# A change to a kernel

A Trainium2 kernel in Tile for eight cores. Each change is traced through the code before it is run; then its result is given, and at the end why.

## The inputs

From the reference program:

~~~python
kernel_name = 'mk_seq_postln_d2_jaxref_r8_7d7fcf'
~~~

The reference program's inputs, by name, type and shape, before any split over the cores:

~~~text
L0_attn_x: bfloat16 [8, 256, 128]
L0_attn_Wq: bfloat16 [128, 128]
L0_attn_bq: bfloat16 [128]
L0_attn_Wk: bfloat16 [128, 128]
L0_attn_bk: bfloat16 [128]
L0_attn_Wv: bfloat16 [128, 128]
L0_attn_bv: bfloat16 [128]
L0_attn_Wo: bfloat16 [128, 128]
L0_attn_bo: bfloat16 [128]
L0_ffn_Ws: bfloat16 [128, 8]
L0_ffn_bs: bfloat16 [8]
L0_ffn_W1: bfloat16 [8, 128, 512]
L0_ffn_b1: bfloat16 [8, 512]
L0_ffn_W2: bfloat16 [8, 512, 128]
L0_ffn_b2: bfloat16 [8, 128]
L1_attn_Wq: bfloat16 [128, 128]
L1_attn_bq: bfloat16 [128]
L1_attn_Wl: bfloat16 [128, 32]
L1_attn_bl: bfloat16 [32]
L1_attn_Wk: bfloat16 [32, 128]
L1_attn_bk: bfloat16 [128]
L1_attn_Wv: bfloat16 [32, 128]
L1_attn_bv: bfloat16 [128]
L1_attn_Wo: bfloat16 [128, 128]
L1_attn_bo: bfloat16 [128]
L1_ffn_keys: bfloat16 [16, 128]
L1_ffn_w1: bfloat16 [16, 512, 128]
L1_ffn_b1: bfloat16 [16, 512]
L1_ffn_w2: bfloat16 [16, 128, 512]
L1_ffn_b2: bfloat16 [16, 128]
L1_ffn_rw: bfloat16 [16, 128]
L1_ffn_rb: bfloat16 [16]
~~~

## The kernel

This version passes the check below.

~~~python
import contextlib
import numpy as np
import ml_dtypes
import concourse.bass as bass
from concourse import mybir
from concourse.masks import make_identity
F32 = mybir.dt.float32
BF = mybir.dt.bfloat16
F16 = mybir.dt.float16
I32 = mybir.dt.int32
AF = mybir.ActivationFunctionType
OP = mybir.AluOpType
AX = mybir.AxisListType
ET = mybir.EngineType
NH, HD, D, T2, P = 16, 8, 128, 2, 128
E0, E1, F = 8, 16, 512
NITER, NC_ = 4, 32
SC = float(1.0 / np.sqrt(8.0))
ALL8 = [list(range(8))]
def input_shard_spec():
    ax = ("core_a", "core_b", "hbm")
    return {
        "L0_attn_x": (ax, None, None),
        "L1_ffn_w1": (ax, None, None),
        "L1_ffn_w2": (ax, None, None),
        "L1_ffn_b1": (ax, None),
    }
def _tables():
    ident = np.eye(P, dtype=np.float32)
    pos = np.arange(256, dtype=np.float32).reshape(P, T2)
    inv = 1.0 / 10000.0 ** (np.arange(0, HD, 2, dtype=np.float32) / HD)
    fr = pos[:, :, None] * inv[None, None, :]
    emb = np.concatenate([fr, fr], -1)
    cosT = np.tile(np.cos(emb).transpose(2, 1, 0), (NH, 1, 1)).reshape(P, 256)
    sinT = np.tile(np.sin(emb).transpose(2, 1, 0), (NH, 1, 1)).reshape(P, 256)
    ct = np.concatenate([cosT, sinT], 1).astype(np.float32)
    pp = np.arange(P)
    frac = ((pp % NC_ + 1) / (NC_ + 1.0)).astype(np.float32)[:, None]
    e8 = (pp % 32 == 8).astype(np.float32)[:, None]
    cf = np.concatenate([frac, e8, ident], 1).astype(np.float32)
    selc = (pp[:, None] % NC_ == np.arange(NC_)[None, :]).astype(np.float16)
    sp = np.zeros((P, 2, 4, P), np.float32)
    for h in range(NH):
        gg, j = h // 4, h % 4
        for d in range(HD):
            sp[8 * h + d, 0, gg, 32 * j + d] = 1.0
            if d < 4:
                sp[8 * h + d + 4, 1, gg, 32 * j + d] = -1.0
            else:
                sp[8 * h + d - 4, 1, gg, 32 * j + d] = 1.0
    cs = sp.reshape(P, 1024).astype(ml_dtypes.bfloat16)
    return cf, ct, selc, ident.astype(ml_dtypes.bfloat16), cs
def kernel(tc, ins, outs):
    nc = tc.nc
    v, s, g, pe, sy = nc.vector, nc.scalar, nc.gpsimd, nc.tensor, nc.sync
    cf_np, ct_np, ch_np, cb_np, cs_np = _tables()
    cfd = nc.inline_tensor(cf_np, name="cft")
    ctd = nc.inline_tensor(ct_np, name="ctt")
    chd = nc.inline_tensor(ch_np, name="cht")
    cbd = nc.inline_tensor(cb_np, name="cbt")
    csd = nc.inline_tensor(cs_np, name="cst")
    out = outs[0]
    EXPLN = "natural_log_exp_and_others"
    st = contextlib.ExitStack()
    with st:
        cp = st.enter_context(tc.sbuf_pool(name="const", bufs=1))
        wk = st.enter_context(tc.sbuf_pool(name="work", bufs=1))
        st.enter_context(tc.manual_schedule(engines={ET.PE, ET.Activation, ET.DVE, ET.Pool}))
        s.preload_act_table_set(EXPLN)
        xt = cp.tile([P, T2, D], BF, name="xt")
        wn = cp.tile([P, 4, D], BF, name="wn")
        cb = cp.tile([P, 128], BF, name="cb")
        cs = cp.tile([P, 8, 128], BF, name="cs")
        ct = cp.tile([P, 2, 256], F32, name="ct")
        cf = cp.tile([P, cf_np.shape[1]], F32, name="cf")
        brow = cp.tile([1, 5, D], BF, name="brow")
        W1 = cp.tile([P, E0, F], BF, name="W1")
        W1b = cp.tile([P, E0, F], BF, name="W1b")
        W2 = cp.tile([P, E0, 4, D], BF, name="W2")
        chh = cp.tile([P, NC_], F16, name="chh")
        ws0 = cp.tile([P, 2, E0], BF, name="ws0")
        b20 = cp.tile([E0, D], BF, name="b20")
        w1n = cp.tile([P, 2, 4, D], BF, name="w1n")
        w2n = cp.tile([P, 2, F], BF, name="w2n")
        b1T1 = cp.tile([P, 2, 4], BF, name="b1T1")
        wq1 = cp.tile([P, 2, D], BF, name="wq1")
        wl1 = cp.tile([P, 2, 32], BF, name="wl1")
        for t_ in (ws0, wq1, wl1):
            v.memset(t_[:, 1], 0.0)
        wkv = cp.tile([33, 2, D], BF, name="wkv")
        wo1 = cp.tile([P, D], BF, name="wo1")
        keys = cp.tile([E1, D], BF, name="keys")
        rw = cp.tile([E1, D], BF, name="rw")
        rb = cp.tile([E1, 1], BF, name="rb")
        b21 = cp.tile([E1, D], BF, name="b21")
        sy.dma_start(out=xt[:], in_=ins["L0_attn_x"][0].rearrange("(p t) d -> p t d", t=2))
        s.dma_start(out=wn[:, 0, :], in_=ins["L0_attn_Wq"][:, :])
        sy.dma_start(out=wn[:, 1, :], in_=ins["L0_attn_Wk"][:, :])
        s.dma_start(out=wn[:, 2, :], in_=ins["L0_attn_Wv"][:, :])
        sy.dma_start(out=ct[:], in_=ctd[:, :].rearrange("p (a i) -> p a i", a=2))
        make_identity(nc, cb[:])
        for i, n in enumerate(("bq", "bk", "bv", "bo")):
            g.dma_start(out=brow[:, i, :], in_=ins["L0_attn_" + n][None, :])
        sy.dma_start(out=cs[:], in_=csd[:, :].rearrange("p (a i) -> p a i", a=8))
        sy.dma_start(out=wn[:, 3, :], in_=ins["L0_attn_Wo"][:, :])
        def load_folded(t_, w, b):
            sy.dma_start(out=t_[0:127, 0], in_=ins[w][0:127, :])
            sy.dma_start(out=t_[0:127, 1], in_=ins[w][127:128, :].to_broadcast(t_[0:127, 1].shape))
            sy.dma_start(out=t_[127:128, 0], in_=ins[b][None, :])
        load_folded(ws0, "L0_ffn_Ws", "L0_ffn_bs")
        sy.dma_start(out=cf[:], in_=cfd[:, :])
        def load_W1(h):
            es = slice(h * 4, h * 4 + 4)
            sy.dma_start(out=W1[0:127, es], in_=ins["L0_ffn_W1"][es, 0:127].rearrange("e d f -> d e f"))
        def load_W1b(h):
            es = slice(h * 4, h * 4 + 4)
            sy.dma_start(
                out=W1b[0:127, es], in_=ins["L0_ffn_W1"][es, 127, :][None].to_broadcast([127, 4, F])
            )
        sy.dma_start(out=w1n[:], in_=ins["L1_ffn_w1"].rearrange("e (p c) d -> p e c d", c=4))
        sy.dma_start(out=w2n[:], in_=ins["L1_ffn_w2"].rearrange("e d f -> d e f"))
        load_W1(0)
        load_folded(wl1, "L1_attn_Wl", "L1_attn_bl")
        load_folded(wq1, "L1_attn_Wq", "L1_attn_bq")
        for i, n in enumerate("kv"):
            sy.dma_start(out=wkv[0:32, i], in_=ins["L1_attn_W" + n][:, :])
            g.dma_start(out=wkv[32:33, i], in_=ins["L1_attn_b" + n][None, :])
        g.dma_start(out=brow[:, 4, :], in_=ins["L1_attn_bo"][None, :])
        load_W1b(0)
        sy.dma_start(out=W1[127:128], in_=ins["L0_ffn_b1"][None])
        sy.dma_start(out=keys[:], in_=ins["L1_ffn_keys"][:, :])
        sy.dma_start(out=rw[:], in_=ins["L1_ffn_rw"][:, :])
        sy.dma_start(out=rb[:], in_=ins["L1_ffn_rb"].rearrange("(p o) -> p o", o=1))
        load_W1(1)
        load_W1b(1)
        sy.dma_start(out=wo1[:], in_=ins["L1_attn_Wo"][:, :])
        sy.dma_start(out=chh[:], in_=chd[:, :])
        sy.dma_start(out=b20[:], in_=ins["L0_ffn_b2"][:, :])
        sy.dma_start(out=b21[:], in_=ins["L1_ffn_b2"][:, :])
        sy.dma_start(out=W2[:], in_=ins["L0_ffn_W2"].rearrange("e (p c) d -> p e c d", c=4))
        idb = cb[:]
        frac = cf[:, 0:1]
        e8c = cf[:, 1:2]
        idf = cf[:, 2:130]
        wrm = cp.tile([P, 256], BF, name="wrm")
        v.memset(wrm[:], 0.0)
        ones_b = cp.tile([1, 256], BF, name="ones_b")
        v.memset(ones_b[:], 1.0)
        eps = cp.tile([P, 1], F32, name="eps")
        v.memset(eps[:], 1e-5)
        ones_c = cp.tile([P, 1], BF, name="ones_c")
        v.memset(ones_c[:], 1.0)
        wlT = cp.tile([33, P], BF, name="wlT")
        v.memset(wlT[32:33, :], 0.0)
        v.memset(wlT[32:33, 127:128], 1.0)
        vaug = cp.tile([P, T2, NH, 9], BF, name="vaug")
        v.memset(vaug[:, :, :, 8:9], 1.0)
        xa = []
        for i in range(3):
            t_ = cp.tile([P, T2, D], BF if i == 1 else F32, name=f"xa{i}")
            g.memset(t_[:, :, 127:128], 1.0)
            xa.append(t_)
        xr = [cp.tile([P, T2, D], F32, name=f"xr{i}") for i in range(3)]
        def full_x(l):
            v.tensor_reduce(out=xr[l][:, :, 127], in_=xa[l][:, :, 0:127], axis=AX.X, op=OP.add, negate=True)
            g.tensor_copy(xr[l][:, :, 0:127], xa[l][:, :, 0:127])
        wqp = cp.tile([P, NH, 32], BF, name="wqp")
        wkp = cp.tile([P, NH, 32], BF, name="wkp")
        g.memset(wqp[:], 0.0)
        g.memset(wkp[:], 0.0)
        def fold_w1(i):
            es = slice(i * 2, i * 2 + 2)
            g.tensor_tensor(W1[0:127, es], W1[0:127, es], W1b[0:127, es], OP.subtract)
        g.dma_start(out=b1T1[:], in_=ins["L1_ffn_b1"].rearrange("e (p c) -> p e c", c=4))
        def fold_w1n():
            a = w1n[:].rearrange("p e c d -> p (e c) d")
            g.tensor_tensor(
                a[:, :, 0:127], a[:, :, 0:127], a[:, :, 127:128].to_broadcast([P, 8, 127]), OP.subtract
            )
            g.tensor_copy(a[:, :, 127], b1T1[:].rearrange("p e c -> p (e c)"))
        fold_w1n()
        for i in range(4):
            fold_w1(i)
        w12o = cp.tile([P, 2, 8, P], BF, name="w12o")
        w12 = cp.tile([P, E1, 8, P], BF, name="w12")
        ps = st.enter_context(tc.psum_pool(name="ps", bufs=1))
        def mt(shape, dt, name):
            return ps.tile(shape, dt, tag="m", name=name, bufs=3)
        def bg(shape, name, dt=F32):
            return ps.tile(shape, dt, tag="big", name=name, bufs=2)
        def sg(shape, dt, name):
            return ps.tile(shape, dt, tag="po", name=name, bufs=1)
        class Prep:
            def __init__(self, k):
                self.k, self.n = k, 0
            def half(self):
                if self.n == 0:
                    self.pt = mt([P, 2, 4, P], BF, "prep")
                e, k = self.n, self.k
                for c in range(4):
                    src = w1n[:, e, c, :] if k == 0 else w2n[:, e, :].rearrange("d (p c) -> d c p", c=4)[:, c, :]
                    pe.transpose(self.pt[:, e, c, :], src, idb)
                self.n += 1
                if self.n == 2:
                    v.tensor_copy(w12o[:, :, 4 * k : 4 * k + 4, :], self.pt[:])
        def warm(t_, n):
            for i in range(n):
                pe.matmul(t_[:, 0:256], wrm[:, 0:128], wrm[:], start=True, stop=True, skip_group_check=True)
        def warm_m(n):
            warm(mt([P, 512], F32, "dmy"), n)
        qkT = [cp.tile([P, 8, T2, P], BF, name=f"qkT{l}") for l in range(2)]
        PT = cp.tile([P, NH, T2, T2, P], BF, name="PT")
        chk = cp.tile([P, 2, 32], F32, name="chk")
        flag = [cp.tile([1, 1], I32, name=f"flag{l}") for l in range(2)]
        def scores(kq, qof, u):
            gg, pr = u // 2, u % 2
            pb = bg([P, 2, T2, 256], "pb")
            for kt in range(2):
                for jj in range(2):
                    j = pr * 2 + jj
                    r = slice(32 * j, 32 * j + 32)
                    pe.matmul(
                        pb[:, jj, kt, :],
                        kq[r, 4 + gg, kt, :],
                        qof(r, gg),
                        start=(kt == 0),
                        stop=(kt == 1),
                        skip_group_check=True,
                        tile_position=(32 * j, 0),
                    )
            return pb
        late_acts = []
        def probs_times_v(kq, va, qof, first, fill):
            po = sg([P, T2, NH, 16], F32, "po")
            pbs = list(first)
            for u in range(len(pbs), 2):
                pbs.append(scores(kq, qof, u))
            for u in range(8):
                h0 = u * 2
                s.activation(PT[:, h0 : h0 + 2], pbs[u][:], AF.Exp, scale=SC)
                if u < 6:
                    pbs.append(scores(kq, qof, u + 2))
                for h in (h0, h0 + 1):
                    for t in range(2):
                        for kt in range(2):
                            pe.matmul(
                                po[:, t, h, 0:9],
                                PT[:, h, kt, t, :],
                                va[:, kt, h, :],
                                start=(kt == 0),
                                stop=(kt == 1),
                                skip_group_check=True,
                            )
                if u in fill:
                    fill[u]()
            for f in late_acts:
                f()
            late_acts.clear()
            return po
        def residual(res, bo):
            pp = mt([P, T2, D], F32, "pp")
            ppf = pp[:].rearrange("p t d -> p (t d)")
            pe.matmul(ppf, res[0], res[1].rearrange("p t d -> p (t d)"), start=True, stop=False, skip_group_check=True)
            pe.matmul(
                pp[:], ones_b[:, 0:128], bo[:, None, :].to_broadcast([1, T2, D]),
                start=False, stop=False, skip_group_check=True,
            )
            return pp
        def attn_out(po, wo, pp, flag_t, mid=None, mid2=None):
            ri = wk.tile([P, T2, NH], F32, name="ri", tag="ri", bufs=1)
            v.reciprocal(ri[:], po[:, :, :, 8])
            oo = wk.tile([P, T2, D], BF, name="oo", tag="oo", bufs=1)
            v.tensor_mul(
                oo[:].rearrange("p t (h d) -> p (t h) d", d=8),
                po[:].rearrange("p t h c -> p (t h) c")[:, :, 0:8],
                ri[:].rearrange("p t h -> p (t h)")[:, :, None].to_broadcast([P, 32, 8]),
            )
            if callable(pp):
                pp = pp()
            if mid is not None:
                mid()
            pt = mt([P, T2, P], BF, "pt")
            for t in range(2):
                pe.transpose(pt[:, t, :], oo[:, t, :], idb)
            oT = wk.tile([P, T2, P], BF, name="oT", tag="oT", bufs=1)
            v.tensor_copy(oT[:], pt[:])
            if flag_t is not None:
                ck = wk.tile([P, 2, 32], BF, name="ck", tag="ck", bufs=1)
                cs_ = wk.tile([P, 1], F32, name="cs_", tag="cs_", bufs=1)
                csb = wk.tile([P, 1], BF, name="csb", tag="csb", bufs=1)
                v.tensor_copy(chk[:, 0], po[:, :, :, 8])
                v.tensor_copy(chk[:, 1], ri[:])
                v.tensor_scalar(ck[:], chk[:], 1e-30, None, OP.is_ge, OP.add, accum_out=cs_[:])
                v.tensor_copy(csb[:], cs_[:])
            if mid2 is not None:
                mid2()
            for t in range(2):
                pe.matmul(pp[:, t, :], oT[:, t, :], wo, start=False, stop=True, skip_group_check=True)
            if flag_t is not None:
                pf = mt([1, 1], F32, "pf")
                pe.matmul(pf[:], csb[:], ones_c[:], start=True, stop=True)
                s.copy(flag_t[:], pf[:])
            return pp
        def layernorm(y, dst, w=D, full=None, mid=None):
            bst = wk.tile([P, T2, 6], F32, name="bst", tag="bst", bufs=1)
            mv = wk.tile([P, T2, 2], F32, name="mv", tag="mv", bufs=2)
            rs = wk.tile([P, T2], F32, name="rs", tag="rs", bufs=2)
            for t in range(2):
                v.bn_stats(bst[:, t], y[:, t, :])
            for t in range(2):
                v.bn_aggr(mv[:, t], bst[:, t])
            if mid is not None:
                mid()
            s.activation(rs[:], mv[:, :, 1], AF.Ln, bias=eps[:])
            s.activation(rs[:], rs[:], AF.Exp, scale=-0.5)
            def apply(o, n):
                for t in range(2):
                    v.tensor_scalar(
                        o[:, t, 0:n], y[:, t, 0:n], mv[:, t, 0:1], rs[:, t : t + 1], OP.subtract, OP.mult
                    )
            apply(dst, w)
            if full is not None:
                return lambda: apply(full, D)
        def safe_attention(l, kq, va, wo, bo, res, dst):
            v.tensor_scalar(kq[:, 4:8], kq[:, 4:8], e8c, None, OP.add)
            kqv = kq[:].rearrange("p (w g) t i -> p w g (t i)", w=2)
            vav = va[:].rearrange("p t (g j) c -> p t g (j c)", g=4)
            mp = wk.tile([P, T2, 4, 32], BF, name="mp", tag="mp", bufs=1)
            v.memset(mp[:], 0.0)
            kst = wk.tile([P, 2, 256], BF, name="kst", tag="kst", bufs=1)
            vst = wk.tile([P, T2, 36], BF, name="vst", tag="vst", bufs=1)
            pst = wk.tile([P, 4, T2, 256], BF, name="pst", tag="pst", bufs=1)
            po = wk.tile([P, T2, NH, 9], F32, name="pos", tag="pos", bufs=1)
            pov = po[:].rearrange("p t (g j) c -> p t g (j c)", g=4)
            with tc.For_i(0, 4, hint_engines=()) as gg:
                one = bass.ds(gg, 1)
                v.tensor_copy(kst[:], kqv[:, :, one, :].rearrange("p w o i -> p w (o i)"))
                v.tensor_copy(vst[:], vav[:, :, one, :].rearrange("p t o i -> p t (o i)"))
                for w in range(2):
                    for pr in range(2):
                        pa = bg([P, 2, T2, 256], "pa")
                        for t in range(2):
                            for jj in range(2):
                                r = slice(32 * (pr * 2 + jj), 32 * (pr * 2 + jj) + 32)
                                pe.matmul(
                                    pa[:, jj, t, :],
                                    kst[r, w, t * 128 : t * 128 + 128],
                                    kst[r, 1 - w, :],
                                    start=(t == 0),
                                    stop=(t == 1),
                                    skip_group_check=True,
                                    tile_position=(r.start, 0),
                                )
                        js = slice(pr * 2, pr * 2 + 2)
                        if w == 0:
                            v.tensor_reduce(
                                out=mp[:, :, js, 8],
                                in_=pa[:].rearrange("p h t k -> p t h k"),
                                axis=AX.X,
                                op=OP.max,
                                negate=True,
                            )
                        else:
                            s.activation(pst[:, js], pa[:], AF.Exp, scale=SC)
                    if w == 0:
                        pm = mt([P, T2, P], BF, "pm")
                        for t in range(2):
                            pe.transpose(pm[:, t, :], mp[:, t], idb)
                        v.tensor_tensor(kst[:, 0], pm[:].rearrange("p t i -> p (t i)"), kst[:, 0], OP.add)
                pg = mt([P, T2, 4, 9], F32, "pog")
                for j in range(4):
                    for t in range(2):
                        for kt in range(2):
                            pe.matmul(
                                pg[:, t, j, :],
                                pst[:, j, kt, t * 128 : t * 128 + 128],
                                vst[:, kt, j * 9 : j * 9 + 9],
                                start=(kt == 0),
                                stop=(kt == 1),
                                skip_group_check=True,
                            )
                v.tensor_copy(
                    pov[:, :, one, :].rearrange("p t o i -> p t (o i)"), pg[:].rearrange("p t j c -> p t (j c)")
                )
            y = attn_out(po, wo, residual(res, bo), None)
            layernorm(y, dst, 127)
        def load_flag(l):
            return nc.values_load(
                flag[l][:],
                engines=[ET.PE, ET.Activation, ET.DVE, ET.Pool, ET.SP],
                min_val=0,
                max_val=8192,
                skip_runtime_bounds_check_because="a count of 8192 comparisons",
            )
        def fallback(l, bad, *a):
            with tc.If(bad >= 8192, preferred_fallthrough_block=False, label=f"fb{l}") as c:
                pass
            with c.Else():
                s.preload_act_table_set(EXPLN)
                safe_attention(l, *a)
                if l == 1:
                    s.preload_act_table(AF.Gelu)
        wsf = cp.tile([P, E0], F32, name="wsf")
        wvp = cp.tile([P, D], BF, name="wvp")
        wg1 = cp.tile([P, E1], F32, name="wg1")
        dmy = bg([P, 512], "dmy")
        warm(dmy, 13)
        px = mt([P, T2, P], BF, "px")
        pw_ = bg([P, 3, P], "pw_", BF)
        pA = mt([P, 2, 256], F32, "pA")
        pv = mt([P, T2, D], F32, "pv")
        xT = wk.tile([P, T2, P], BF, name="xT")
        wT0 = wk.tile([P, 3, D], BF, name="wT0")
        woT0 = cp.tile([P, D], BF, name="woT0")
        for t in range(2):
            pe.transpose(px[:, t, :], xt[:, t, :], idb)
        v.tensor_copy(xT[:], px[:])
        warm(dmy, 1)
        for i in range(2):
            pe.transpose(pw_[:, i, :], wn[:, i, :], idb)
        v.tensor_copy(wT0[:, 0:2], pw_[:, 0:2, :])
        for i in range(2):
            pe.matmul(pA[:, i, :], brow[:, i, :], ones_b[:], start=(i == 0), stop=False, skip_group_check=True)
        for i in range(2):
            pe.matmul(pA[:, i, :], wT0[:, i, :], xT[:], start=False, stop=True, skip_group_check=True)
        tcs = wk.tile([P, 2, 2, 256], BF, name="tcs")
        for i in range(2):
            for a in range(2):
                v.tensor_tensor(tcs[:, i, a], pA[:, i, :], ct[:, a, :], OP.mult)
        pe.transpose(pw_[:, 2, :], wn[:, 2, :], idb)
        s.copy(wT0[:, 2], pw_[:, 2, :])
        pe.matmul(
            pv[:], ones_b[:, 0:128], brow[:, 2:3, :].to_broadcast([1, T2, D]),
            start=True, stop=False, skip_group_check=True,
        )
        for t in range(2):
            pe.matmul(pv[:, t, :], xT[:, t, :], wT0[:, 2, :], start=False, stop=True, skip_group_check=True)
        kq = qkT[0]
        qof = lambda r, gg: kq[r, gg, :, :]
        kqv = kq[:].rearrange("p (w g) t i -> p g w (t i)", w=2)
        sps = {}
        def spread(gg, eng, part=(0, 1)):
            if 0 in part:
                sps[gg] = mt([P, 2, 256], F32, "sp")
            sp = sps[gg]
            for i in part:
                for a in range(2):
                    pe.matmul(
                        sp[:, i, :], cs[:, a * 4 + gg, :], tcs[:, i, a],
                        start=(a == 0), stop=(a == 1), skip_group_check=True,
                    )
            if 1 in part:
                eng(kqv[:, gg], sp[:])
        dmy = bg([P, 512], "dmy")
        for i, eng in enumerate((s.copy, v.tensor_copy)):
            sp0 = mt([P, 256], F32, "sp0")
            for a in range(2):
                pe.matmul(
                    sp0[:], cs[:, a * 4, :], tcs[:, i, a], start=(a == 0), stop=(a == 1), skip_group_check=True
                )
                if i == 0:
                    warm(dmy, 1)
            eng(kqv[:, 0, i], sp0[:])
        warm(dmy, 3)
        first = [scores(kq, qof, u) for u in range(2)]
        v.tensor_copy(vaug[:, :, :, 0:8], pv[:].rearrange("p t (h d) -> p t h d", d=8))
        spread(1, v.tensor_copy)
        spread(2, v.tensor_copy)
        def fill_wo():
            pw = mt([P, P], BF, "pw")
            pe.transpose(pw[:], wn[:, 3, :], idb)
            v.tensor_copy(woT0[:], pw[:])
        def fill_fold():
            v.tensor_tensor(wsf[:], ws0[:, 0], ws0[:, 1], OP.subtract)
            v.tensor_tensor(wlf[:], wl1[:, 0], wl1[:, 1], OP.subtract)
        wlf = wk.tile([P, 32], BF, name="wlf")
        def fold_l1a():
            pwl = mt([32, P], BF, "pwl")
            pe.transpose(pwl[:], wlf[:], idb)
            v.tensor_copy(wlT[0:32, :], pwl[:])
            q3 = lambda i: wq1[:, i].rearrange("p (h d) -> p h d", d=8)
            v.tensor_tensor(wqp[:, :, 0:8], q3(0), q3(1), OP.subtract)
        def fold_l1b():
            pkv = mt([P, 2, D], F32, "pkv")
            pe.matmul(
                pkv[:].rearrange("p a d -> p (a d)"), wlT[:], wkv[:].rearrange("p a d -> p (a d)"),
                start=True, stop=True, skip_group_check=True,
            )
            late_acts.append(lambda: s.copy(wkp[:, :, 0:8], pkv[:, 0, :].rearrange("p (h d) -> p h d", d=8)))
            late_acts.append(lambda: s.copy(wvp[:], pkv[:, 1, :]))
        wgn = wk.tile([E1, P], F32, name="wgn")
        def fold_r1a():
            r2 = wk.tile([E1, P], F32, name="r2")
            kk = wk.tile([E1, P], F32, name="kk")
            k2 = wk.tile([E1, 1], F32, name="k2")
            v.scalar_tensor_tensor(r2[:], keys[:], 2.0, rw[:], OP.mult, OP.add)
            v.tensor_mul(kk[:], keys[:], keys[:])
            v.tensor_reduce(out=k2[:], in_=kk[:], axis=AX.X, op=OP.add)
            v.tensor_scalar(wgn[:, 0:127], r2[:, 0:127], r2[:, 127:128], None, OP.subtract)
            v.tensor_tensor(wgn[:, 127:128], rb[:], k2[:], OP.subtract)
        def fold_r1b():
            pg = mt([P, E1], F32, "pg")
            pe.transpose(pg[:], wgn[:], idf[0:E1, 0:E1])
            late_acts.append(lambda: s.copy(wg1[:], pg[:]))
        pps = []
        fill = {
            0: lambda: spread(3, None, (0,)),
            1: lambda: spread(3, v.tensor_copy, (1,)),
            2: lambda: (p1.half(), fill_fold(), warm_m(1)),
            3: lambda: (p1.half(), fill_wo(), fold_r1a()),
            4: lambda: (p0.half(), fold_l1a(), warm_m(1)),
            5: lambda: (p0.half(), warm_m(1)),
            6: lambda: (fold_l1b(), fold_r1b(), warm_m(1)),
        }
        p1, p0 = Prep(1), Prep(0)
        po = probs_times_v(kq, vaug, qof, first, fill)
        dmy = bg([P, 512], "dmy")
        y = attn_out(
            po, woT0[:], lambda: residual((idb, xt[:]), brow[:, 3, :]), flag[0],
            mid=lambda: warm(dmy, 4), mid2=lambda: warm(dmy, 3),
        )
        warm(dmy, 4)
        layernorm(y, xa[0], 127)
        bad = load_flag(0)
        fallback(0, bad, qkT[0], vaug, woT0[:], brow[:, 3, :], (idb, xt[:]), xa[0])
        warm(sg([P, 512], F32, "dmy"), 4)
        ptx = mt([P, T2, P], F32, "ptx")
        for t in range(2):
            pe.transpose(ptx[:, t, :], xa[0][:, t, :], idf)
        x1Tf = wk.tile([P, T2, P], F32, name="x1Tf")
        x1T = wk.tile([P, T2, P], BF, name="x1T")
        v.tensor_copy(x1Tf[:], ptx[:])
        s.copy(x1T[:], ptx[:])
        pr0 = mt([P, T2, E0], F32, "pr0")
        for t in range(2):
            pe.matmul(pr0[:, t, :], x1Tf[:, t, :], wsf[:], start=True, stop=True, skip_group_check=True)
        mx = wk.tile([P, T2], F32, name="mx")
        v.tensor_reduce(out=mx[:], in_=pr0[:], axis=AX.X, op=OP.max, negate=True)
        el = wk.tile([P, T2, E0], F32, name="el")
        sm = wk.tile([P, T2], F32, name="sm")
        for t in range(2):
            s.activation(el[:, t], pr0[:, t, :], AF.Exp, bias=mx[:, t : t + 1], accum_out=sm[:, t : t + 1])
        s.preload_act_table(AF.Gelu_apprx_tanh)
        rsm = wk.tile([P, T2], F32, name="rsm")
        v.reciprocal(rsm[:], sm[:])
        pet = cp.tile([P, E0, T2], F32, name="pet")
        pte = pet[:].rearrange("p e t -> p t e")
        v.tensor_tensor(pte, el[:], rsm[:, :, None].to_broadcast([P, T2, E0]), OP.mult)
        full_x(0)
        mine = cp.tile([P, 8, T2], F32, name="mine")
        with tc.collective(replica_groups=ALL8, shared_outs=[mine[:]], sems=1) as cc:
            (recv,) = cc.sems
            cc.remote_dma_broadcast_einops(mine[:], pet[:], remote_sem=recv, rearrange="R p S f -> S p R f")
            cc.wait_inc(recv, 16, acquire=[mine[:]])
        def up(e, halves=(0, 1)):
            if 0 in halves:
                hs.append(wk.tile([P, 4, 256], BF, name="hT", tag="hT", bufs=3))
            hT = hs[e]
            w1e = W1[:, e, :].rearrange("d (p c) -> d c p", c=4)
            for hf in halves:
                ph = mt([P, 2, 256], F32, "ph")
                for c in range(2):
                    pe.matmul(
                        ph[:, c, :], w1e[:, hf * 2 + c, :], x1T[:], start=True, stop=True, skip_group_check=True
                    )
                s.activation(hT[:, hf * 2 : hf * 2 + 2, :], ph[:], AF.Gelu_apprx_tanh)
        def down(e, hT):
            pe_out = pout[e // 4][:, e % 4] if e < 6 else pout[2][:, e - 6]
            for t in range(2):
                for c in range(4):
                    pe.matmul(
                        pe_out[:, t, :],
                        hT[:, c, t * 128 : t * 128 + 128],
                        W2[:, e, c, :],
                        start=(c == 0),
                        stop=(c == 3),
                        skip_group_check=True,
                    )
        hs = []
        up(0)
        up(1, (0,))
        pout = [bg([P, 4, T2, D], f"out{i}") for i in range(2)]
        warm(sg([P, 512], F32, "dmy"), 6)
        pE = sg([P, 4, P], F32, "pE")
        mcol = mine[:].rearrange("p s t -> p (s t)").rearrange("p (c j) -> p j c", j=4)
        mrep = wk.tile([P, 4, 4, NC_], F32, name="mrep")
        lo = wk.tile([P, 1], F32, name="lo")
        v.memset(lo[:], 0.0)
        thr = wk.tile([P, 1], F32, name="thr")
        v.tensor_copy(thr[:], frac)
        for j in range(4):
            v.tensor_copy(mrep[:, j], mcol[:, j, :, None].to_broadcast([P, 4, NC_]))
            pe.transpose(pE[:, j, :], mrep[:, j], idf)
        junk = wk.tile([P, 512], BF, name="junk")
        def search(it):
            Wn = (NC_ + 1.0) ** -(it + 1)
            cnt = wk.tile([P, 1], F16, name="cnt", tag="cnt", bufs=2)
            with nc.allow_low_precision(reason="counts up to 512 are exact in fp16"):
                v.tensor_scalar(
                    junk[:], pE[:].rearrange("p j i -> p (j i)"), thr[:], None, OP.is_ge, OP.add, accum_out=cnt[:]
                )
            pre = wk.tile([P, 1], F32, name="pre", tag="pre", bufs=2)
            if it < NITER - 1:
                v.scalar_tensor_tensor(pre[:], frac, Wn, lo[:], OP.mult, OP.add)
            pc = pout[1][:, 2, 0, 0:NC_]
            pe.matmul(pc, cnt[:].to_broadcast([P, P]), chh[:], start=True, stop=True)
            n = wk.tile([P, 1], F32, name="n", tag="n", bufs=2)
            j4 = wk.tile([P, NC_], F32, name="j4", tag="j4", bufs=2)
            v.tensor_scalar(j4[:], pc, 255.5, None, OP.is_ge, OP.add, accum_out=n[:])
            if it < NITER - 1:
                v.scalar_tensor_tensor(thr[:], n[:], Wn, pre[:], OP.mult, OP.add)
            v.scalar_tensor_tensor(lo[:], n[:], Wn, lo[:], OP.mult, OP.add)
        def share_thr():
            thr8 = cp.tile([P, 8, 1], F32, name="thr8")
            with tc.collective(replica_groups=ALL8, shared_outs=[thr8[:]], sems=1) as cc:
                (recv,) = cc.sems
                cc.remote_dma_broadcast_einops(thr8[:], lo[:], remote_sem=recv, repeat="R p f -> S p R f")
                cc.wait_inc(recv, 16, acquire=[thr8[:]])
            with tc.collective(replica_groups=ALL8, shared_outs=[w12[:]], sems=1) as cc:
                (recv,) = cc.sems
                cc.remote_dma_broadcast_einops(
                    w12[:].rearrange("p (r e) c f -> p r (e c f)", r=8), w12o[:].rearrange("p e c f -> p (e c f)"),
                    remote_sem=recv, repeat="R p f -> S p R f",
                )
                cc.wait_inc(recv, 16, acquire=[w12[:]])
            return thr8
        def gates():
            wgt = wk.tile([P, T2, E0], F32, name="wgt")
            v.tensor_tensor(wgt[:], pte, thr8[:].rearrange("p e o -> p o e").to_broadcast([P, T2, E0]), OP.is_ge)
            v.tensor_mul(wgt[:], wgt[:], pte)
            pwt = mt([E0, T2, P], F32, "pwt")
            for t in range(2):
                pe.transpose(pwt[:, t, :], wgt[:, t, :], idf)
            return wgt, pwt
        for e in range(E0):
            if e + 1 < E0:
                up(e + 1, (1,) if e == 0 else (0, 1))
            if e == 2:
                search(1)
            if e == 5:
                search(3)
                pout.append(sg([P, 2, T2, D], F32, "out2"))
            if e == 6:
                py = mt([P, T2, D], F32, "py")
                pyf = py[:].rearrange("p t d -> p (t d)")
                pe.matmul(
                    pyf, idf, xr[0][:].rearrange("p t d -> p (t d)"), start=True, stop=False, skip_group_check=True
                )
            if e == 7:
                wgt, pwt = gates()
            down(e, hs[e])
            if e == 6:
                thr8 = share_thr()
            if e == 0:
                search(0)
            if e == 3:
                search(2)
        wgT = wk.tile([E0, T2, P], BF, name="wgT")
        tmps = {}
        def scale_v(e0, ne):
            src = pout[e0 // 4][:, e0 % 4 : e0 % 4 + ne] if e0 < 6 else pout[2][:, e0 - 6 : e0 - 6 + ne]
            t_ = wk.tile([P, ne, T2, D], BF, name=f"tmp{e0}")
            v.tensor_tensor(
                t_[:],
                src,
                wgt[:, :, e0 : e0 + ne].rearrange("p t e -> p e t")[:, :, :, None].to_broadcast([P, ne, T2, D]),
                OP.mult,
            )
            for i in range(ne):
                tmps[e0 + i] = t_[:, i]
        def scale_s(e):
            t_ = wk.tile([P, T2, D], BF, name=f"tmp{e}")
            for t in range(2):
                s.activation(t_[:, t, :], pout[e // 4][:, e % 4, t, :], AF.Identity, scale=wgt[:, t, e : e + 1])
            tmps[e] = t_[:]
        def add_up(e, stop=False):
            pe.matmul(
                pyf, idb, tmps[e].rearrange("p t d -> p (t d)"), start=False, stop=stop, skip_group_check=True
            )
        scale_v(0, 2)
        scale_s(4)
        scale_s(5)
        scale_v(2, 2)
        s.copy(wgT[:], pwt[:])
        s.preload_act_table_set(EXPLN)
        scale_v(6, 1)
        scale_v(7, 1)
        for e in (0, 1, 4, 2, 3, 5):
            add_up(e)
        for t in range(2):
            pe.matmul(py[:, t, :], wgT[:, t, :], b20[:], start=False, stop=False, skip_group_check=True)
        for e in (6, 7):
            add_up(e, e == 7)
        late = layernorm(py, xa[1], 127, xr[1])
        warm(bg([P, 512], "dmy"), 12)
        x2T = wk.tile([P, T2, P], BF, name="x2T")
        ptx = mt([P, T2, P], BF, "ptx2")
        for t in range(2):
            pe.transpose(ptx[:, t, :], xa[1][:, t, :], idb)
        v.tensor_copy(x2T[:], ptx[:])
        dmy = bg([P, 512], "dmy")
        warm(dmy, 2)
        kq1 = qkT[1]
        qof1 = lambda r, gg: kq1[r, gg, :, :]
        def project(gg, eng):
            pqk = mt([P, 2, 256], F32, "pqk")
            pe.matmul(pqk[:, 0], wqp[:, gg * 4 : gg * 4 + 4, :], x2T[:], start=True, stop=True, skip_group_check=True)
            pe.matmul(pqk[:, 1], wkp[:, gg * 4 : gg * 4 + 4, :], x2T[:], start=True, stop=True, skip_group_check=True)
            eng(kq1[:].rearrange("p (w g) t i -> p g w (t i)", w=2)[:, gg], pqk[:])
        for i, (w_, eng) in enumerate(((wqp, s.copy), (wkp, v.tensor_copy))):
            pqk0 = mt([P, 256], F32, "pqk0")
            pe.matmul(pqk0[:], w_[:, 0:4, :], x2T[:], start=True, stop=True, skip_group_check=True)
            eng(kq1[:].rearrange("p (w g) t i -> p g w (t i)", w=2)[:, 0, i], pqk0[:])
        first = [scores(kq1, qof1, u) for u in range(2)]
        pv = mt([P, T2, D], F32, "pv1")
        for t in range(2):
            pe.matmul(pv[:, t, :], x2T[:, t, :], wvp[:], start=True, stop=True, skip_group_check=True)
        v.tensor_copy(vaug[:, :, :, 0:8], pv[:].rearrange("p t (h d) -> p t h d", d=8))
        project(1, v.tensor_copy)
        project(2, v.tensor_copy)
        warm_m(2)
        late()
        pps = []
        def res_half(t):
            if t == 0:
                pps.append(mt([P, T2, D], F32, "pp"))
            pe.matmul(pps[0][:, t, :], idf, xr[1][:, t, :], start=(t == 0), stop=False, skip_group_check=True)
        def res_bias():
            pp = pps[0]
            pe.matmul(
                pp[:], ones_b[:, 0:128], brow[:, 4, None, :].to_broadcast([1, T2, D]),
                start=False, stop=False, skip_group_check=True,
            )
            return pp
        fill = {
            0: lambda: (project(3, v.tensor_copy), warm_m(1)),
            1: lambda: (res_half(0), warm_m(1)),
            2: lambda: (res_half(1), warm_m(1)),
            3: lambda: warm_m(3),
            4: lambda: warm_m(2),
            5: lambda: warm_m(3),
            6: lambda: warm_m(2),
        }
        po = probs_times_v(kq1, vaug, qof1, first, fill)
        dmy = bg([P, 512], "dmy")
        y = attn_out(po, wo1[:], res_bias, flag[1], mid=lambda: warm(dmy, 5), mid2=lambda: warm(dmy, 3))
        warm(dmy, 4)
        layernorm(y, xa[2], 127)
        s.preload_act_table(AF.Gelu)
        bad = load_flag(1)
        fallback(1, bad, qkT[1], vaug, wo1[:], brow[:, 4, :], (idf, xr[1][:]), xa[2])
        warm(sg([P, 512], F32, "dmy"), 4)
        ptx = mt([P, T2, P], F32, "ptx3")
        for t in range(2):
            pe.transpose(ptx[:, t, :], xa[2][:, t, :], idf)
        x3Tf = wk.tile([P, T2, P], F32, name="x3Tf")
        x3T = wk.tile([P, T2, P], BF, name="x3T")
        s.copy(x3T[:], ptx[:])
        v.tensor_copy(x3Tf[:], ptx[:])
        full_x(2)
        def up1(e, mid=None):
            hT = wk.tile([P, 4, 256], BF, name="hT", tag="hT", bufs=3)
            for hf in range(2):
                sh = [P, 2, 256]
                ph = sg(sh, F32, "ph4") if (2 * e + hf) % 4 == 3 else mt(sh, F32, "ph4")
                for c in range(2):
                    pe.matmul(
                        ph[:, c, :], w12[:, e, 2 * hf + c, :], x3T[:], start=True, stop=True, skip_group_check=True
                    )
                s.activation(hT[:, 2 * hf : 2 * hf + 2], ph[:], AF.Gelu)
                if hf == 0 and mid is not None:
                    mid()
            return hT
        hs = [up1(0)]
        pr1 = bg([P, T2, E1], "pr1")
        for t in range(2):
            pe.matmul(pr1[:, t, :], x3Tf[:, t, :], wg1[:], start=True, stop=True, skip_group_check=True)
        lg = pr1
        m8 = wk.tile([P, T2, 8], F32, name="m8")
        for t in range(2):
            v.max(m8[:, t, :], lg[:, t, :])
        ex = wk.tile([P, T2, E1], F32, name="ex")
        v.tensor_tensor(ex[:], lg[:], m8[:, :, 0:1].to_broadcast([P, T2, E1]), OP.subtract)
        hs.append(up1(1, lambda: s.activation(ex[:], ex[:], AF.Tanh, scale=0.5)))
        w1g = wk.tile([P, T2, E1], F32, name="w1g")
        v.tensor_tensor(w1g[:], lg[:], m8[:, :, 3:4].to_broadcast([P, T2, E1]), OP.is_ge)
        den = wk.tile([P, T2, E1], F32, name="den")
        v.tensor_scalar(den[:], ex[:], -1.0, 1.0, OP.mult, OP.add)
        v.reciprocal(den[:], den[:])
        v.scalar_tensor_tensor(ex[:], ex[:], 1.0, den[:], OP.add, OP.mult)
        v.tensor_mul(w1g[:], w1g[:], ex[:])
        sm1 = wk.tile([P, T2], F32, name="sm1")
        v.tensor_reduce(out=sm1[:], in_=w1g[:], axis=AX.X, op=OP.add)
        rsm1 = wk.tile([P, T2], F32, name="rsm1")
        v.reciprocal(rsm1[:], sm1[:])
        v.tensor_tensor(w1g[:], w1g[:], rsm1[:, :, None].to_broadcast([P, T2, E1]), OP.mult)
        y = wk.tile([P, T2, D], F32, name="ysum")
        def down1(e):
            if e < 4 and e % 2:
                po = pos[e - 1][1]
            else:
                po = bg([P, 2 if e < 4 else 1, T2, D], "po1")
            full, po = po, po[:, e % 2 if e < 4 else 0]
            for c in range(4):
                for t in range(2):
                    pe.matmul(
                        po[:, t, :],
                        hs[e][:, c, t * 128 : t * 128 + 128],
                        w12[:, e, 4 + c, :],
                        start=(c == 0 and t == 0),
                        stop=(c == 3),
                        skip_group_check=True,
                    )
            return po, full
        pos = []
        for e in range(E1):
            pos.append(down1(e))
            if e + 2 < E1:
                hs.append(up1(e + 2))
            if e == 6:
                pwT = bg([E1, T2, P], "pwT")
                for t in range(2):
                    pe.transpose(pwT[:, t, :], w1g[:, t, :], idf)
                wT1 = wk.tile([E1, T2, P], BF, name="wT1")
                v.tensor_copy(wT1[:], pwT[:])
            if e == 7:
                pb2 = bg([P, T2, D], "pb2")
                for t in range(2):
                    pe.matmul(pb2[:, t, :], wT1[:, t, :], b21[:], start=True, stop=True, skip_group_check=True)
            if e >= 3:
                for ee in (0, 1, 2, 3) if e == 3 else (e,):
                    for t in range(2):
                        v.scalar_tensor_tensor(
                            y[:, t, :], pos[ee][0][:, t, :], w1g[:, t, ee : ee + 1],
                            (xr[2] if ee == 0 else y)[:, t, :], OP.mult, OP.add,
                        )
            if e == 7:
                v.tensor_tensor(y[:], y[:], pb2[:], OP.add)
        s.preload_act_table_set(EXPLN)
        yo = cp.tile([P, T2, D], BF, name="yo")
        layernorm(y, yo)
        gath = cp.tile([P, 8, T2 * D], BF, name="gath")
        outv = out[:, :, :].rearrange("r (p t) d -> p r (t d)", t=2)
        with tc.collective(replica_groups=ALL8, shared_outs=[gath[0:64], gath[64:128]], sems=2) as cc:
            hv = [slice(0, 64), slice(64, 128)]
            for i, h in enumerate(hv):
                cc.remote_dma_broadcast_einops(
                    gath[h], yo[h].rearrange("p t d -> p (t d)"), remote_sem=cc.sems[i], repeat="R p f -> S p R f"
                )
            for i, h in enumerate(hv):
                cc.wait_inc(cc.sems[i], 16, acquire=[gath[h]])
        for i, h in enumerate(hv):
            (sy if i == 0 else s).dma_start(out=outv[h], in_=gath[h])
~~~

## The check

Each version is built for the chip and then run in the instruction-level simulator with its race detector on. The run must end, and the outputs must be finite and agree with the reference within bounds. A version can fail by a data race, a semaphore race, a deadlock, NaN or inf, wrong values, a read of memory that it has not written, or a refusal by the build. The simulator fills memory that was never written with NaN and refuses most reads of bytes that still belong to an earlier tile. Tile gives a tile its slot at its first write; tiles of one tag take their slots in the order in which the code first writes them, while other ready work may be reordered; a deadlock over slots is found when the kernel is built.

## Change 1, to the kernel above

~~~diff
--- before.py
+++ after.py
@@ -253,9 +253,6 @@
                             )
                 if u in fill:
                     fill[u]()
-            for f in late_acts:
-                f()
-            late_acts.clear()
             return po
         def residual(res, bo):
             pp = mt([P, T2, D], F32, "pp")
@@ -266,7 +263,7 @@
                 start=False, stop=False, skip_group_check=True,
             )
             return pp
-        def attn_out(po, wo, pp, flag_t, mid=None, mid2=None):
+        def attn_out(po, wo, pp, flag_t, mid=None, mid2=None, mid3=None):
             ri = wk.tile([P, T2, NH], F32, name="ri", tag="ri", bufs=1)
             v.reciprocal(ri[:], po[:, :, :, 8])
             oo = wk.tile([P, T2, D], BF, name="oo", tag="oo", bufs=1)
@@ -296,6 +293,8 @@
                 mid2()
             for t in range(2):
                 pe.matmul(pp[:, t, :], oT[:, t, :], wo, start=False, stop=True, skip_group_check=True)
+            if mid3 is not None:
+                mid3()
             if flag_t is not None:
                 pf = mt([1, 1], F32, "pf")
                 pe.matmul(pf[:], csb[:], ones_c[:], start=True, stop=True)
@@ -508,9 +507,9 @@
             1: lambda: spread(3, v.tensor_copy, (1,)),
             2: lambda: (p1.half(), fill_fold(), warm_m(1)),
             3: lambda: (p1.half(), fill_wo(), fold_r1a()),
-            4: lambda: (p0.half(), fold_l1a(), warm_m(1)),
+            4: lambda: (p0.half(), warm_m(1)),
             5: lambda: (p0.half(), warm_m(1)),
-            6: lambda: (fold_l1b(), fold_r1b(), warm_m(1)),
+            6: lambda: (fold_l1a(), warm_m(1)),
         }
         p1, p0 = Prep(1), Prep(0)
         po = probs_times_v(kq, vaug, qof, first, fill)
@@ -518,12 +517,16 @@
         y = attn_out(
             po, woT0[:], lambda: residual((idb, xt[:]), brow[:, 3, :]), flag[0],
             mid=lambda: warm(dmy, 4), mid2=lambda: warm(dmy, 3),
+            mid3=lambda: (fold_l1b(), fold_r1b()),
         )
-        warm(dmy, 4)
+        warm(dmy, 5)
         layernorm(y, xa[0], 127)
+        for f in late_acts:
+            f()
         bad = load_flag(0)
         fallback(0, bad, qkT[0], vaug, woT0[:], brow[:, 3, :], (idb, xt[:]), xa[0])
         warm(sg([P, 512], F32, "dmy"), 4)
+        dmy = sg([P, 512], F32, "dmy")
         ptx = mt([P, T2, P], F32, "ptx")
         for t in range(2):
             pe.transpose(ptx[:, t, :], xa[0][:, t, :], idf)
@@ -532,6 +535,7 @@
         v.tensor_copy(x1Tf[:], ptx[:])
         s.copy(x1T[:], ptx[:])
         pr0 = mt([P, T2, E0], F32, "pr0")
+        warm(dmy, 3)
         for t in range(2):
             pe.matmul(pr0[:, t, :], x1Tf[:, t, :], wsf[:], start=True, stop=True, skip_group_check=True)
         mx = wk.tile([P, T2], F32, name="mx")
@@ -580,7 +584,7 @@
         up(0)
         up(1, (0,))
         pout = [bg([P, 4, T2, D], f"out{i}") for i in range(2)]
-        warm(sg([P, 512], F32, "dmy"), 6)
+        warm(dmy, 6)
         pE = sg([P, 4, P], F32, "pE")
         mcol = mine[:].rearrange("p s t -> p (s t)").rearrange("p (c j) -> p j c", j=4)
         mrep = wk.tile([P, 4, 4, NC_], F32, name="mrep")
@@ -602,7 +606,7 @@
             pre = wk.tile([P, 1], F32, name="pre", tag="pre", bufs=2)
             if it < NITER - 1:
                 v.scalar_tensor_tensor(pre[:], frac, Wn, lo[:], OP.mult, OP.add)
-            pc = pout[1][:, 2, 0, 0:NC_]
+            pc = mt([P, NC_], F32, "pc")[:] if it == 3 else pout[1][:, 2, 0, 0:NC_]
             pe.matmul(pc, cnt[:].to_broadcast([P, P]), chh[:], start=True, stop=True)
             n = wk.tile([P, 1], F32, name="n", tag="n", bufs=2)
             j4 = wk.tile([P, NC_], F32, name="j4", tag="j4", bufs=2)
@@ -692,7 +696,7 @@
         for e in (6, 7):
             add_up(e, e == 7)
         late = layernorm(py, xa[1], 127, xr[1])
-        warm(bg([P, 512], "dmy"), 12)
+        warm(bg([P, 512], "dmy"), 15)
         x2T = wk.tile([P, T2, P], BF, name="x2T")
         ptx = mt([P, T2, P], BF, "ptx2")
         for t in range(2):
@@ -711,6 +715,7 @@
             pqk0 = mt([P, 256], F32, "pqk0")
             pe.matmul(pqk0[:], w_[:, 0:4, :], x2T[:], start=True, stop=True, skip_group_check=True)
             eng(kq1[:].rearrange("p (w g) t i -> p g w (t i)", w=2)[:, 0, i], pqk0[:])
+        warm(dmy, 3)
         first = [scores(kq1, qof1, u) for u in range(2)]
         pv = mt([P, T2, D], F32, "pv1")
         for t in range(2):
@@ -743,7 +748,8 @@
         }
         po = probs_times_v(kq1, vaug, qof1, first, fill)
         dmy = bg([P, 512], "dmy")
-        y = attn_out(po, wo1[:], res_bias, flag[1], mid=lambda: warm(dmy, 5), mid2=lambda: warm(dmy, 3))
+        y = attn_out(po, wo1[:], res_bias, flag[1], mid=lambda: warm(dmy, 5), mid2=lambda: warm(dmy, 3),
+                     mid3=lambda: warm(dmy, 3))
         warm(dmy, 4)
         layernorm(y, xa[2], 127)
         s.preload_act_table(AF.Gelu)
@@ -822,7 +828,7 @@
                 for t in range(2):
                     pe.transpose(pwT[:, t, :], w1g[:, t, :], idf)
                 wT1 = wk.tile([E1, T2, P], BF, name="wT1")
-                v.tensor_copy(wT1[:], pwT[:])
+                s.copy(wT1[:], pwT[:])
             if e == 7:
                 pb2 = bg([P, T2, D], "pb2")
                 for t in range(2):
@@ -841,8 +847,8 @@
         layernorm(y, yo)
         gath = cp.tile([P, 8, T2 * D], BF, name="gath")
         outv = out[:, :, :].rearrange("r (p t) d -> p r (t d)", t=2)
-        with tc.collective(replica_groups=ALL8, shared_outs=[gath[0:64], gath[64:128]], sems=2) as cc:
-            hv = [slice(0, 64), slice(64, 128)]
+        hv = [slice(32 * i, 32 * i + 32) for i in range(4)]
+        with tc.collective(replica_groups=ALL8, shared_outs=[gath[h] for h in hv], sems=4) as cc:
             for i, h in enumerate(hv):
                 cc.remote_dma_broadcast_einops(
                     gath[h], yo[h].rearrange("p t d -> p (t d)"), remote_sem=cc.sems[i], repeat="R p f -> S p R f"
@@ -850,4 +856,4 @@
             for i, h in enumerate(hv):
                 cc.wait_inc(cc.sems[i], 16, acquire=[gath[h]])
         for i, h in enumerate(hv):
-            (sy if i == 0 else s).dma_start(out=outv[h], in_=gath[h])
+            (s if i % 2 else sy).dma_start(out=outv[h], in_=gath[h])
~~~

### Trace

1. The hunks in order.
 - `probs_times_v`: drops the `late_acts` loop and its `clear()`.
 - `attn_out`: gains `mid3`, called after the two `pp` matmuls and before `pf = mt([1, 1], F32, "pf")`.
 - `fill`: entry 4 loses `fold_l1a`; entry 6 is now `fold_l1a` plus `warm_m(1)`, so `pwl` and one `dmy` on tag "m".
 - Layer 0 `attn_out`: `mid3` runs `fold_l1b` and `fold_r1b` (`pkv`, `pg`, tag "m"); `warm` goes 4 to 5; the `late_acts` loop now follows `layernorm`.
 - A second "po" `dmy` is made after the fallback, written by `warm(dmy, 3)` and `warm(dmy, 6)`.
 - `search(3)`: `pc` moves to an "m" tile.
 - Layer 1: 15 warm matmuls instead of 12, `warm(dmy, 3)` before `scores`, and `mid3=lambda: warm(dmy, 3)`.
 - `wT1` is copied by `s.copy`.
 - The output gather uses four 32-partition parts, four semaphores and four stores.

2. PSUM shape. Tag "m" has `bufs=3`, with at most 2 KiB per tile (`[P, 2, 256]` F32): 3 banks. Tag "big" has 2 slots of 4 KiB: 4 banks. Tag "po" is 1 bank. All 8 banks are taken, matching the 16 KiB per partition that the Trainium skill's PSUM page gives. No tile outgrows its slot: `pc` is 128 bytes and `dmy` 2 KiB.

3. Early folds. `fold_l1a` at u = 6 reads `wlf`, written by `fill_fold` at u = 2, and writes `wlT[0:32]` and `wqp[:, :, 0:8]`. `wlT[32:33]` was set by memsets at the start. `fold_l1b` reads `wlT` later. `fold_r1b` reads `wgn`, written whole at u = 3 (columns 0:127 and 127:128). All sources are written before their first read, under those names.

4. "m" slots at u = 6 and u = 7. `pwl` is read by `v.tensor_copy(wlT[0:32, :], pwl[:])`, which follows at once; the warm tile has no reader. Both become free without help from later code. Entering `attn_out`, the three "m" slots can all come free.

5. First writes of "m" tiles inside layer 0 `attn_out`, in code order: `pp` (the matmuls of `residual`), `pt` (transposes), `pkv` (`pe.matmul(pkv[:]...`), `pg` (`pe.transpose(pg[:], wgn[:], ...)`), `pf` (`pe.matmul(pf[:], csb[:], ones_c[:], ...)`). `dmy` in `mid` and `mid2` is on tag "big" and takes nothing here.
 - `pp`: slot A. `pt`: slot B. `pkv`: slot C.
 - `pt` is last read by `v.tensor_copy(oT[:], pt[:])`, already ahead of these, so `pg` gets slot B.
 - `pf` needs a fourth slot, so A, B or C must come free.

6. Question: which instruction frees one of them?
 - Slot A, `pp`: `attn_out` returns it as `y`. Its last readers are `v.bn_stats(bst[:, t], y[:, t, :])` and the `apply` lines in `layernorm`, `y[:, t, 0:n]` with `rs[:, t : t + 1]`. `rs` comes from two `s.activation` instructions.
 - Slot C, `pkv`: its readers are `s.copy(wkp[:, :, 0:8], ...)` and `s.copy(wvp[:], ...)`, deferred in `late_acts` and issued only after `layernorm(y, xa[0], 127)`.
 - Slot B, `pg`: its reader is `s.copy(wg1[:], pg[:])`, deferred likewise.

7. Question: can ScalarE reach any of these before `pf` is written? Its code order from `attn_out` on is `s.copy(flag_t[:], pf[:])`, then `layernorm`'s Ln, then its Exp, then the three `late_acts` copies. The first reads `pf`. The kernel enters `tc.manual_schedule(engines={ET.PE, ET.Activation, ET.DVE, ET.Pool})`, which by its name and arguments hands the order on those four engines to the code. The Trainium skill's PSUM page states that the ScalarE queue is strict FIFO, so once issued in that order a blocked copy holds back all behind it.
 - `pf` matmul waits for a slot.
 - The slot waits for a `late_acts` copy, or for `apply`, which waits for Exp.
 - Each of those stands behind `s.copy(flag_t[:], pf[:])` on ScalarE.
 - That copy waits for the `pf` matmul.
 The cycle closes with no way out by any of the three slots.

8. Could scheduling freedom break it? If ScalarE work could be moved, the copies of `pkv` are ready once its matmul is done and could go first, freeing slot C. The internals of `manual_schedule` are not printed. Activation is in its engine set, and the code hand-places deferred ScalarE copies through `late_acts`, which suggests that code order rules there. In the earlier kernel those copies came before `attn_out`, so the slots of `pkv` and `pg` were free for `pt` and `pf`; moving them past the flag copy removes that.

9. "po" tag. The first `dmy` after the fallback is written by 4 matmuls and never read. The second is first written at `warm(dmy, 3)`, last at `warm(dmy, 6)`, and the next "po" tile, `pE`, is written after. Between them only `mt` and `bg` tiles are made. Closed by the order of those lines.

10. `pc` in `search(3)`. At e = 5 the preceding `up(6)` `ph` tiles are read by Gelu activations already issued, so a slot comes free. `pc` is written whole by one start/stop matmul and read by `j4`. `pE` is read by `junk` before `out2` takes the "po" slot. Closes.

11. Layer 1. `warm(dmy, 3)` before `scores` writes the "big" tile already in use; `first` takes the other slot and then this one. `mid3` there allocates no "m" tile, so its slots are `pp`, `pt`, `pf`: three, and no stall. `s.copy(wT1[:], pwT[:])` reads PSUM and writes bf16 SBUF, which ScalarE may do; its inputs `w1g` and the transposes precede it.

12. Gather. Four 32-partition slices cover 0 to 127; each has its own semaphore, is waited to 16 with its own `acquire`, and its store follows. `yo` is complete before. The Trainium skill's DMA page counts a landed transfer as the full 16, and no two parts share a count.

13. Weighing. The only fault is in steps 5 to 7: four live "m" tiles on three slots, with every release behind the ScalarE copy that needs the fourth tile. It is met in layer 0, before any value could go wrong, and a slot cycle is found at the build. The remaining doubt is whether ScalarE may be reordered despite `manual_schedule`. The forecast is a deadlock.

Verdict before the run: it deadlocks (chance of passing: 10 in 100).

### Result

The version deadlocked.

~~~text
concourse.bass_interp.DeadlockException: Deadlock detected!
Tile pf_490 (needed by I-491, InstMatmult from kernel.py::300) is waiting for a slot of tag 'm' of pool 'ps' (bufs=3); all of that tag's slots are held by pg_488, pkv_486, pp_462.
If the tiles on a line above must be live at the same time, raise bufs= for their tag or give some of them another tag.
Core 0, ins I-492, InstTensorCopy from kernel.py::301 deadlocked waiting for instruction I-491, InstMatmult from kernel.py::300 to complete in instruction I-492
Core 0, ins I-493, InstMatmult from kernel.py::208 deadlocked waiting for instruction I-491, InstMatmult from kernel.py::300 to start in instruction I-493
Core 0, ins I-494, InstMatmult from kernel.py::208 deadlocked waiting for instruction I-493, InstMatmult from kernel.py::208 to start in instruction I-494
Core 0, ins I-495, InstMatmult from kernel.py::208 deadlocked waiting for instruction I-494, InstMatmult from kernel.py::208 to start in instruction I-495
Core 0, ins I-505, InstActivation from kernel.py::313 deadlocked waiting for instruction I-492, InstTensorCopy from kernel.py::301 to start in instruction I-505
Core 0, ins I-506, InstActivation from kernel.py::314 deadlocked waiting for instruction I-505, InstActivation from kernel.py::313 to complete in instruction I-506
Core 0, ins I-507, InstTensorScalarPtr from kernel.py::317 deadlocked waiting for instruction I-506, InstActivation from kernel.py::314 to complete in instruction I-507
Core 0, ins I-508, InstTensorScalarPtr from kernel.py::317 deadlocked waiting for instruction I-506, InstActivation from
~~~

## Trying a fix

Steps 5 to 7 found this: `pf_490` waits while `pp_462`, `pkv_486` and `pg_488` hold tag 'm', bufs=3, and I-492, the flag copy, waits for I-491. The repair must free a slot before the folds take theirs; writing and copying `pf` before `mid3` does that.

~~~diff
--- before.py
+++ after.py
@@ -294,10 +294,10 @@
             for t in range(2):
                 pe.matmul(pp[:, t, :], oT[:, t, :], wo, start=False, stop=True, skip_group_check=True)
-            if mid3 is not None:
-                mid3()
             if flag_t is not None:
                 pf = mt([1, 1], F32, "pf")
                 pe.matmul(pf[:], csb[:], ones_c[:], start=True, stop=True)
                 s.copy(flag_t[:], pf[:])
+            if mid3 is not None:
+                mid3()
             return pp
         def layernorm(y, dst, w=D, full=None, mid=None):
~~~

The order becomes `pp`, `pt`, `pf`, `pkv`, `pg`. The first three fit; `pkv` and `pg` reuse the slots of `pt` and `pf`, whose readers `oT` and the flag copy stand ahead. Then `pp`, `pkv` and `pg` are live, exactly three, and `layernorm` takes no PSUM tile before `late_acts` runs. Layer 1 only warms a big tile in `mid3`. The remaining risk is a hidden fault later, above all the four-part gather, since the deadlock came before it. Chance of passing: 87 in 100.

The patched version passed the check.

The run confirms that writing `pf` and copying the flag ahead of `mid3` ends the deadlock; the patched version was not run on a chip. The patch cures the fault. "The repair must free a slot before the folds take theirs" is too strong: issuing the deferred copies inside `mid3` would also free one in time. Given up: the folds, and layer 1's `warm(dmy, 3)`, now follow the `pf` matmul. The gather passed only with the rest.

## Why change 1 failed

The deciding rule comes from the code and the message: four live tiles need four slots, and here every release stood behind the instruction that needed the fourth. With ScalarE kept in code order, a deferred copy cannot free its tile while an earlier copy on that engine waits.

In the first kernel the loop over `late_acts` ended `probs_times_v`, ahead of `attn_out`, so `pkv` and `pg` were read before `pf` asked for a slot.

On a chip. The build stops while the instructions are being ordered, so no program exists and nothing reaches a chip.

The trace in hindsight. Steps 5 to 7 decided it and hold. Step 12 borrows the 16 of a single DMA, whereas in this gather the 16 is eight senders each adding 2 to every receiver's semaphore. Step 8 rested on a guess about `manual_schedule`; the message bears it out, since I-505 waits for I-492 to start. The trace named no second fault. The failing run stopped at this cycle and simulated nothing in steps 9 to 12. The patched version passed with those lines kept, except that layer 1's `mid3` now runs after the flag copy.

To carry over. When a change moves the first writes or the reads of tiles that share a tag, count the tiles live at each first write against `bufs`. Where they already fill it, check that at least one slot's last reads and writes do not depend on that write, be it through data, through the order of an engine or through the order in which tiles take their slots.
